# A change to a kernel

A Trainium2 kernel in Tile for eight cores. Each change is traced through the code before it is run; then its result is given, and at the end why.

## The inputs

From the reference program:

~~~python
kernel_name = 'mk_adj_ffn_d1_adj_r2_23b90b'
~~~

The reference program's inputs, by name, type and shape, before any split over the cores:

~~~text
x: bfloat16 [3327, 128]
adj: bfloat16 [3327, 3327]
L0_gnn_gat_W: bfloat16 [3, 128, 128]
L0_gnn_gat_a: bfloat16 [3, 256, 1]
L0_gnn_edge_Wih: bfloat16 [384, 128]
L0_gnn_edge_Whh: bfloat16 [384, 128]
L0_gnn_edge_bih: bfloat16 [384]
L0_gnn_edge_bhh: bfloat16 [384]
L0_gnn_node_Wih: bfloat16 [384, 128]
L0_gnn_node_Whh: bfloat16 [384, 128]
L0_gnn_node_bih: bfloat16 [384]
L0_gnn_node_bhh: bfloat16 [384]
L0_ffn_Wr: bfloat16 [128, 8]
L0_ffn_br: bfloat16 [8]
L0_ffn_ln_g: bfloat16 [8, 128]
L0_ffn_ln_b: bfloat16 [8, 128]
L0_ffn_W1: bfloat16 [8, 128, 512]
L0_ffn_b1: bfloat16 [8, 512]
L0_ffn_W2: bfloat16 [8, 512, 128]
L0_ffn_b2: bfloat16 [8, 128]
~~~

## The kernel

This version passes the check below. Lines that stand in the diff are not repeated here, as marked.

~~~python
# ... lines 1 to 3 stand in the diff
N = 3327
D = 128
NC = 8
L = 416
Q = 104
KT = 26
NE = 8
H = 512
NH = 3
EPS = 1e-5
HI = 64.0
SEL = 129.0
F32 = mybir.dt.float32
BF = mybir.dt.bfloat16
U32 = mybir.dt.uint32
AF = mybir.ActivationFunctionType
OP = mybir.AluOpType
AX = mybir.AxisListType
# ... lines 22 to 28 stand in the diff
            for h in range(NH):
                c[32 * g + 3 * k + h, 128 + h] = 1.0
# ... lines 31 to 163 stand in the diff
        V.tensor_copy(wa[:], p[:, 0:NH])
        def split3(dst, src, shape, nm):
            r1 = cp.tile(shape, F32, name=nm + "r1")
            V.tensor_copy(dst(0), src)
            V.tensor_tensor(r1[:], src, dst(0), OP.subtract)
            V.tensor_copy(dst(1), r1[:])
# ... lines 170 to 187 stand in the diff
        V.tensor_reduce(gt[:], p[:, 0:9 * KT].rearrange("p (t k h) -> p t h k", k=3, h=NH), AX.X, OP.add)
        gm = cp.tile([128, KT, NH], F32, name="gm")
        V.tensor_tensor(gm[:], mu[:].unsqueeze(2).broadcast_to([128, KT, NH]),
                        cs[:].unsqueeze(1).broadcast_to([128, KT, NH]), OP.mult)
        V.tensor_tensor(gt[:], gt[:], gm[:], OP.subtract)
        V.tensor_tensor(gt[:], gt[:], rs[:].unsqueeze(2).broadcast_to([128, KT, NH]), OP.mult)
        split3(lambda k: Gs[:, :, 3 * k:3 * k + 3], gt[:], [128, KT, NH], "g")
        AT = bp.tile([128, KT, L], BF, name="AT")
        P = bp.tile([128, KT, L], BF, name="P")
        ad = cp.tile([Q, 4, Q], BF, name="ad")
        for T in range(4):
            dsl = A[:, T, bass.ds(pid_v * L + T, Q, 4)]
            V.tensor_tensor(ad[:, T, :], dsl, idb[0:Q, 0:Q], OP.mult)
# ... lines 201 to 223 stand in the diff
        V.tensor_tensor(el[:].rearrange("h (q t) -> h t q", t=4),
                        pu[0:NH, 0:L].rearrange("h (t q) -> h t q", q=Q),
                        e2[:].rearrange("h (t q) -> h t q", q=Q), OP.max)
        ev = cp.tile([128, NH, KT], F32, name="ev")
        with tc.collective(replica_groups=[list(range(NC))], shared_outs=[ev[:]], sems=1) as cc:
            (recv,) = cc.sems
# ... lines 230 to 473 stand in the diff
~~~

## The check

Each version is built for the chip and then run in the instruction-level simulator with its race detector on. The run must end, and the outputs must be finite and agree with the reference within bounds. A version can fail by a data race, a semaphore race, a deadlock, NaN or inf, wrong values, a read of memory that it has not written, or a refusal by the build. The simulator fills memory that was never written with NaN and refuses most reads of bytes that still belong to an earlier tile. Tile gives a tile its slot at its first write; tiles of one tag take their slots in the order in which the code first writes them, while other ready work may be reordered; a deadlock over slots is found when the kernel is built.

## Change 1, to the kernel above

~~~diff
--- before.py
+++ after.py
@@ -1,3 +1,4 @@
+import ml_dtypes
 import numpy as np
 import concourse.bass as bass
 from concourse import mybir
@@ -22,7 +23,7 @@
 def input_shard_spec():
     return {}
 def _consts():
-    c = np.zeros((128, 128 + 12 + 384), np.float32)
+    c = np.zeros((128, 273 + 96), np.float32)
     c[:, :128] = np.eye(128)
     for g in range(4):
         for k in range(3):
@@ -31,133 +32,135 @@
         for h in range(NH):
             c[32 * g + h, 131 + h] = 1.0
             c[32 * g + 3 + h, 134 + h] = 1.0
-    for h in range(NH):
-        c[h, 140 + 128 * h:140 + 128 * (h + 1)] = 1.0
-    return c
+    c[:, 137:265] = np.eye(128)
+    c[127, 137:265] = -1.0
+    c[:, 264] = 0.0
+    c[:, 265:273] = np.arange(8)[None, :]
+    for w in range(2):
+        for T in range(4):
+            for h in range(NH):
+                for g in range(4):
+                    c[32 * g + 3 * w + h, 273 + 12 * (4 * w + T) + 4 * h + T] = 1.0
+    return c.astype(ml_dtypes.bfloat16)
 def kernel(tc, ins, outs):
     nc = tc.nc
     out = outs[0]
     x, adj = ins["x"], ins["adj"]
     V, S, G, T_ = nc.vector, nc.scalar, nc.gpsimd, nc.tensor
     cdram = nc.inline_tensor(_consts(), name="consts_tab")
-    io = np.tile(np.arange(8, dtype=np.float32), (128, 1))
-    iodram = nc.inline_tensor(io, name="iota_tab")
     pid_s = nc.sync.partition_id()
     pid_v = nc.vector.partition_id()
+    HW = L // 2
     with tc.sbuf_pool(name="const", bufs=1) as cp, \
          tc.sbuf_pool(name="big", bufs=1) as bp, \
          tc.sbuf_pool(name="work", bufs=2) as wp, \
          tc.psum_pool(name="ps", bufs=1) as pp:
-        def psum(shape, dt, tag, bufs):
-            return pp.tile(shape, dt, tag=tag, bufs=bufs, name=tag)
-        ct = cp.tile([128, 524], F32, name="ct")
+        def tpt():
+            return pp.tile([128, 1024], BF, tag="tp", bufs=2, name="tp")
+        def mm():
+            return pp.tile([128, 512], F32, tag="mm", bufs=2, name="mm")
+        def big():
+            return pp.tile([128, 2, 512], F32, tag="big", bufs=2, name="big")
+        ct = cp.tile([128, 369], BF, name="ct")
         nc.scalar.dma_start(out=ct[:], in_=cdram[:, :])
-        iot = cp.tile([128, 8], F32, name="iot")
-        nc.scalar.dma_start(out=iot[:], in_=iodram[:, :])
-        xs = bp.tile([128, KT, D], BF, name="xs")
+        xs = bp.tile([128, KT, D], BF, name="xs", tag="xs")
         G.memset(xs[96:128, KT - 1, :], 0.0)
-        nc.scalar.dma_start(out=xs[0:127, :, :].rearrange("p t d -> p (t d)"),
-                            in_=x[0:127 * KT, :].rearrange("(p t) d -> p (t d)", t=KT))
-        nc.scalar.dma_start(out=xs[127:128, 0:KT - 1, :],
-                            in_=x[127 * KT:N, :].rearrange("(p t) d -> p t d", p=1))
+        nc.sync.dma_start(out=xs[0:127, :, :].rearrange("p t d -> p (t d)"),
+                          in_=x[0:127 * KT, :].rearrange("(p t) d -> p (t d)", t=KT))
+        nc.sync.dma_start(out=xs[127:128, 0:KT - 1, :],
+                          in_=x[127 * KT:N, :].rearrange("(p t) d -> p t d", p=1))
         A = bp.tile([Q, 4, N + 1], BF, name="A", tag="A")
         G.memset(A[:, :, N:N + 1], 0.0)
-        xl = cp.tile([Q, 4, D], BF, name="xl")
-        r0 = pid_s * L
-        rl = nc.s_assert_within(nc.sync.snap(r0 + (L - 1) - ((pid_s + 1) // 8)), L - 1, N - 1,
-                                skip_runtime_bounds_check_because="core 7 is the only one whose last row is cut by one")
-        for T in range(4):
-            n = Q if T < 3 else Q - 1
-            nc.sync.dma_start(out=A[0:n, T, 0:N], in_=adj[bass.ds(r0 + T, n, 4), :])
-            if T == 3:
-                nc.sync.dma_start(out=A[Q - 1:Q, T, 0:N], in_=adj[bass.ds(rl, 1), :])
-            nc.sync.dma_start(out=xl[0:n, T, :], in_=x[bass.ds(r0 + T, n, 4), :])
-            if T == 3:
-                nc.sync.dma_start(out=xl[Q - 1:Q, T, :], in_=x[bass.ds(rl, 1), :])
         sm = cp.tile([34, D], BF, name="sm")
+        gw = cp.tile([D, NH, D], BF, name="gw")
+        nc.scalar.dma_start(out=gw[:], in_=ins["L0_gnn_gat_W"][:, :, :].rearrange("h k d -> k h d"))
+        nc.scalar.dma_start(out=sm[28:34, :],
+                            in_=ins["L0_gnn_gat_a"][:, :, :].rearrange("h (k d) o -> (h k) (d o)", d=D))
         nc.scalar.dma_start(out=sm[0:8, :], in_=ins["L0_ffn_ln_g"][:, :])
         nc.scalar.dma_start(out=sm[8:16, :], in_=ins["L0_ffn_ln_b"][:, :])
         for i, k in enumerate(("edge_bih", "edge_bhh", "node_bih", "node_bhh")):
             nc.scalar.dma_start(out=sm[16 + 3 * i:19 + 3 * i, :],
                                 in_=ins["L0_gnn_" + k][:].rearrange("(g d) -> g d", d=D))
-        nc.scalar.dma_start(out=sm[28:34, :],
-                            in_=ins["L0_gnn_gat_a"][:, :, :].rearrange("h (k d) o -> (h k) (d o)", d=D))
-        gw = cp.tile([D, NH, D], BF, name="gw")
-        nc.scalar.dma_start(out=gw[:], in_=ins["L0_gnn_gat_W"][:, :, :].rearrange("h k d -> k h d"))
+        xl = cp.tile([Q, 4, D], BF, name="xl")
+        r0 = pid_s * L
+        rl = nc.s_assert_within(nc.sync.snap(r0 + (L - 1) - ((pid_s + 1) // 8)), L - 1, N - 1,
+                                skip_runtime_bounds_check_because="core 7 is the only one whose last row is cut by one")
+        for T in range(4):
+            n = Q if T < 3 else Q - 8
+            nc.sync.dma_start(out=A[0:n, T, 0:N], in_=adj[bass.ds(r0 + T, n, 4), :])
+            if T == 3:
+                nc.sync.dma_start(out=A[n:Q - 1, T, 0:N], in_=adj[bass.ds(r0 + T + 4 * n, 7, 4), :])
+                nc.sync.dma_start(out=A[Q - 1:Q, T, 0:N], in_=adj[bass.ds(rl, 1), :])
+        nc.sync.dma_start(out=xl[0:96].rearrange("q t d -> q (t d)"),
+                          in_=x[bass.ds(r0, 384), :].rearrange("(q t) d -> q (t d)", t=4))
+        nc.sync.dma_start(out=xl[96:Q - 1].rearrange("q t d -> q (t d)"),
+                          in_=x[bass.ds(r0 + 384, 28), :].rearrange("(q t) d -> q (t d)", t=4))
+        nc.sync.dma_start(out=xl[Q - 1:Q, 0:3, :], in_=x[bass.ds(r0 + 412, 3), :].unsqueeze(0))
+        nc.sync.dma_start(out=xl[Q - 1:Q, 3, :], in_=x[bass.ds(rl, 1), :])
         gru_n = {}
         for k in ("edge_Wih", "edge_Whh", "node_Wih", "node_Whh"):
             gru_n[k] = cp.tile([D, 3, D], BF, name="n_" + k)
-            nc.scalar.dma_start(out=gru_n[k][:], in_=ins["L0_gnn_" + k][:, :].rearrange("(g p) d -> p g d", p=D))
+            nc.sync.dma_start(out=gru_n[k][:], in_=ins["L0_gnn_" + k][:, :].rearrange("(g p) d -> p g d", p=D))
+        b1n = cp.tile([NE, H], BF, name="b1n")
+        nc.sync.dma_start(out=b1n[:], in_=ins["L0_ffn_b1"][:, :])
+        b2 = cp.tile([NE, D], BF, name="b2")
+        nc.sync.dma_start(out=b2[:], in_=ins["L0_ffn_b2"][:, :])
         wr = cp.tile([D, NE], BF, name="wr")
-        nc.scalar.dma_start(out=wr[:], in_=ins["L0_ffn_Wr"][:, :])
+        nc.sync.dma_start(out=wr[:], in_=ins["L0_ffn_Wr"][:, :])
         br = cp.tile([Q, NE], BF, name="br")
-        nc.gpsimd.dma_start(out=br[:], in_=ins["L0_ffn_br"][:].partition_broadcast(Q))
-        b1n = cp.tile([D, NE, 4], BF, name="b1n")
-        nc.gpsimd.dma_start(out=b1n[:], in_=ins["L0_ffn_b1"][:, :].rearrange("e (p c) -> p e c", c=4))
-        b2 = cp.tile([NE, D], BF, name="b2")
-        nc.gpsimd.dma_start(out=b2[:], in_=ins["L0_ffn_b2"][:, :])
+        nc.sync.dma_start(out=br[:], in_=ins["L0_ffn_br"][:].partition_broadcast(Q))
         W1 = bp.tile([D, NE, H], BF, name="W1")
+        W2 = bp.tile([D, NE, 4 * D], BF, name="W2")
         nc.sync.dma_start(out=W1[:], in_=ins["L0_ffn_W1"][:, :, :].rearrange("e d h -> d e h"))
-        W2 = bp.tile([D, NE, 4 * D], BF, name="W2")
         nc.sync.dma_start(out=W2[:], in_=ins["L0_ffn_W2"][:, :, :].rearrange("e (p c) d -> p e (c d)", c=4))
-        idf = ct[:, 0:128]
-        idb = cp.tile([128, 128], BF, name="idb")
-        V.tensor_copy(idb[:], idf)
-        selb = cp.tile([128, 12], BF, name="selb")
-        V.tensor_copy(selb[:], ct[:, 128:140])
-        rowb = cp.tile([NH, 3, 128], BF, name="rowb")
-        V.tensor_copy(rowb[:], ct[0:NH, 140:524].rearrange("p (a b) -> p a b", a=3))
+        idb = ct[:, 0:128]
+        idf = cp.tile([128, 128], F32, name="idf")
+        S.copy(idf[:], ct[:, 0:128])
+        selu = cp.tile([128, NH], F32, name="selu")
+        S.copy(selu[:], ct[:, 128:131])
+        iot = cp.tile([Q, NE], F32, name="iot")
+        S.copy(iot[:], ct[0:Q, 265:273])
+        iot = iot[:]
         onesb = cp.tile([128, 128], BF, name="onesb")
         G.memset(onesb[:], 1.0)
-        onesf = cp.tile([128, 128], F32, name="onesf")
+        onesf = cp.tile([NH, 128], F32, name="onesf")
         G.memset(onesf[:], 1.0)
-        mhalf = cp.tile([128, 32], F32, name="mhalf")
-        G.memset(mhalf[:], -0.5)
+        epsc = cp.tile([128, 2], F32, name="epsc")
+        G.memset(epsc[:, 0:1], EPS)
+        G.memset(epsc[:, 1:2], EPS * EPS)
         Gs = cp.tile([128, KT, 32], BF, name="Gs")
         G.memset(Gs[:], 0.0)
         wS = cp.tile([128, KT, 32], BF, name="wS")
         G.memset(wS[:], 0.0)
-        def mean_rstd(src, parts, n, mu, rstd, nm):
+        def mean_var(src, parts, n, mu, vv, nm):
             st = cp.tile([parts, n, 6], F32, name=nm + "st")
             for t in range(n):
-                V.bn_stats(st[:, t, :], src[:, t, :])
+                V.bn_stats(st[:, t, :], src(t))
             dm = cp.tile([parts, n], F32, name=nm + "dm")
-            vv = cp.tile([parts, n], F32, name=nm + "vv")
-            V.tensor_tensor(mu[:], st[:, :, 1], st[:, :, 4], OP.add)
-            V.tensor_scalar(mu[:], mu[:], 0.5, None, OP.mult)
+            V.tensor_tensor(mu, st[:, :, 1], st[:, :, 4], OP.add)
+            V.tensor_scalar(mu, mu, 0.5, None, OP.mult)
             V.tensor_tensor(dm[:], st[:, :, 1], st[:, :, 4], OP.subtract)
             V.tensor_tensor(dm[:], dm[:], dm[:], OP.mult)
-            V.tensor_tensor(vv[:], st[:, :, 2], st[:, :, 5], OP.add)
-            V.tensor_scalar(vv[:], vv[:], 1.0 / D, None, OP.mult)
-            V.scalar_tensor_tensor(vv[:], dm[:], 0.25, vv[:], OP.mult, OP.add)
-            V.tensor_scalar(rstd[:], vv[:], EPS, None, OP.add)
-            G.tensor_tensor(rstd[:], rstd[:], mhalf[0:parts, 0:n], OP.pow)
-            return vv
+            V.tensor_tensor(vv, st[:, :, 2], st[:, :, 5], OP.add)
+            V.tensor_scalar(dm[:], dm[:], 0.25, None, OP.mult)
+            V.scalar_tensor_tensor(vv, vv, 1.0 / D, dm[:], OP.mult, OP.add)
         mu = cp.tile([128, KT], F32, name="mu")
         rs = cp.tile([128, KT], F32, name="rs")
-        mean_rstd(xs, 128, KT, mu, rs, "a")
-        hs = bp.tile([128, KT, D], BF, name="hs")
-        for t in range(KT):
-            G.tensor_scalar(hs[:, t, :], xs[:, t, :], mu[:, t:t + 1], rs[:, t:t + 1], OP.subtract, OP.mult)
-        p = psum([128, 512], BF, "tp", 1)
+        mean_var(lambda t: xs[:, t, :], 128, KT, mu[:], rs[:], "a")
+        S.activation(rs[:], rs[:], AF.Sqrt, bias=epsc[:, 0:1])
+        V.reciprocal(rs[:], rs[:])
+        p = tpt()
         T_.transpose(p[:, 0:34], sm[:, :], idb[0:34, 0:34])
         smT = cp.tile([128, 34], F32, name="smT")
-        V.tensor_copy(smT[:], p[:, 0:34])
+        S.copy(smT[:], p[:, 0:34])
         smTb = cp.tile([128, 34], BF, name="smTb")
-        V.tensor_copy(smTb[:], p[:, 0:34])
-        p = psum([128, 512], BF, "tp", 1)
+        S.copy(smTb[:], p[:, 0:34])
+        p = tpt()
         for h in range(NH):
-            T_.transpose(p[:, h * D:(h + 1) * D], gw[:, h, :], idb[:, :])
+            T_.transpose(p[:, h * D:(h + 1) * D], gw[:, h, :], idb)
         gwT = cp.tile([D, NH, D], BF, name="gwT")
-        V.tensor_copy(gwT[:].rearrange("p a b -> p (a b)"), p[:, 0:NH * D])
-        gruT = {}
-        for k in ("edge_Wih", "edge_Whh", "node_Wih", "node_Whh"):
-            p = psum([128, 512], BF, "tp", 1)
-            for g in range(3):
-                T_.transpose(p[:, g * D:(g + 1) * D], gru_n[k][:, g, :], idb[:, :])
-            gruT[k] = cp.tile([D, 3, D], BF, name="t_" + k)
-            S.copy(gruT[k][:].rearrange("p a b -> p (a b)"), p[:, 0:3 * D])
-        p = psum([128, 512], F32, "mm", 2)
+        S.copy(gwT[:].rearrange("p a b -> p (a b)"), p[:, 0:NH * D])
+        p = mm()
         for h in range(NH):
             T_.matmul(p[:, h:h + 1], gwT[:, h, :], smTb[:, 28 + 2 * h:29 + 2 * h], start=True, stop=True)
         wa = cp.tile([D, NH], F32, name="wa")
@@ -170,18 +173,18 @@
             V.tensor_tensor(dst(2), r1[:], dst(1), OP.subtract)
         waS = cp.tile([D, 9], BF, name="waS")
         split3(lambda k: waS[:, 3 * k:3 * k + 3], wa[:], [D, NH], "wa")
-        p = psum([128, 512], F32, "mm", 2)
+        p = mm()
         T_.matmul(p[:, 0:9], onesb[:, :], waS[:], start=True, stop=True)
         cs = cp.tile([128, NH], F32, name="cs")
         V.tensor_reduce(cs[:], p[:, 0:9].rearrange("p (k h) -> p h k", h=NH), AX.X, OP.add)
         xT = bp.tile([D, KT, 128], BF, name="xT", tag="xT")
-        for t0 in range(0, KT, 4):
-            n = min(4, KT - t0)
-            p = psum([128, 512], BF, "tp", 1)
+        for t0 in range(0, KT, 8):
+            n = min(8, KT - t0)
+            p = tpt()
             for i in range(n):
-                T_.transpose(p[:, i * 128:(i + 1) * 128], xs[:, t0 + i, :], idb[:, :])
+                T_.transpose(p[:, i * 128:(i + 1) * 128], xs[:, t0 + i, :], idb)
             S.copy(xT[:, t0:t0 + n, :].rearrange("p a b -> p (a b)"), p[:, 0:n * 128])
-        p = psum([128, 512], F32, "mm", 2)
+        p = mm()
         for t in range(KT):
             T_.matmul(p[:, 9 * t:9 * t + 9], xT[:, t, :], waS[:], start=True, stop=True)
         gt = cp.tile([128, KT, NH], F32, name="gt")
@@ -201,23 +204,27 @@
             V.tensor_tensor(dsl, dsl, ad[:, T, :], OP.subtract)
             Ar = A[:, T, :].rearrange("q (p t) -> q t p", t=KT)
             t0 = 0
-            for n in (9, 9, 8):
-                p = psum([128, 9 * Q], BF, "at", 2)
+            for g, n in enumerate((9, 9, 8)):
+                p = tpt()
                 for i in range(n):
                     T_.transpose(p[:, i * Q:(i + 1) * Q], Ar[:, t0 + i, :], idb[0:Q, 0:Q])
                 pv = p[:, 0:n * Q].rearrange("p (t q) -> p t q", q=Q)
-                V.tensor_copy(AT[:, t0:t0 + n, T * Q:(T + 1) * Q], pv)
-                S.activation(P[:, t0:t0 + n, T * Q:(T + 1) * Q], pv, AF.Sign)
+                dst = AT[:, t0:t0 + n, T * Q:(T + 1) * Q]
+                if g == 1:
+                    V.tensor_copy(dst, pv)
+                else:
+                    S.copy(dst, pv)
                 t0 += n
-        ps = psum([128, 512], F32, "mm", 2)
+            V.tensor_scalar(P[:, :, T * Q:(T + 1) * Q], AT[:, :, T * Q:(T + 1) * Q], 0.0, None, OP.is_gt)
+        ps = mm()
         for t in range(KT):
             g = t % 4
             T_.matmul(ps[32 * g:32 * g + 32, 0:L], Gs[:, t, :], P[:, t, :],
                       start=(t < 4), stop=(t >= KT - 4), tile_position=(0, 32 * g), skip_group_check=True)
         us = wp.tile([128, L], F32, name="us")
         V.tensor_copy(us[:], ps[:, 0:L])
-        pu = psum([128, 512], F32, "mm", 2)
-        T_.matmul(pu[0:NH, 0:L], ct[:, 128:131], us[:], start=True, stop=True)
+        pu = mm()
+        T_.matmul(pu[0:NH, 0:L], selu[:], us[:], start=True, stop=True)
         el = cp.tile([NH, L], F32, name="el")
         e2 = cp.tile([NH, L], F32, name="e2")
         V.tensor_scalar(e2[:], pu[0:NH, 0:L], 0.2, None, OP.mult)
@@ -230,244 +237,293 @@
             inc = cc.remote_dma_broadcast_einops(ev[:], el[:], remote_sem=recv,
                                                  repeat="R h (q t) -> S (R q) h t", sizes={"t": KT})
             cc.wait_inc(recv, inc, acquire=[ev[:]])
+        xc = bp.tile([128, D, KT], BF, name="xc")
+        V.tensor_tensor(xc[:], xs[:].rearrange("p t d -> p d t"),
+                        mu[:].unsqueeze(1).broadcast_to([128, D, KT]), OP.subtract)
+        rsb = cp.tile([128, KT], BF, name="rsb")
+        V.tensor_copy(rsb[:], rs[:])
+        hs = bp.tile([128, D, KT], BF, name="hs", tag="xs")
+        V.tensor_tensor(hs[:], xc[:], rsb[:].unsqueeze(1).broadcast_to([128, D, KT]), OP.mult)
         mul = cp.tile([Q, 4], F32, name="mul")
         rsl = cp.tile([Q, 4], F32, name="rsl")
-        mean_rstd(xl, Q, 4, mul, rsl, "l")
+        mean_var(lambda t: xl[:, t, :], Q, 4, mul[:], rsl[:], "l")
+        S.activation(rsl[:], rsl[:], AF.Sqrt, bias=epsc[0:Q, 0:1])
+        V.reciprocal(rsl[:], rsl[:])
         hl = cp.tile([Q, 4, D], F32, name="hl")
         for T in range(4):
             V.tensor_scalar(hl[:, T, :], xl[:, T, :], mul[:, T:T + 1], rsl[:, T:T + 1], OP.subtract, OP.mult)
-        p = psum([128, 512], F32, "mm", 2)
+        p = mm()
         for T in range(4):
             T_.transpose(p[:, T * Q:(T + 1) * Q], hl[:, T, :], idf[0:Q, 0:Q])
         hT = cp.tile([D, L], F32, name="hT")
         hTb = cp.tile([D, L], BF, name="hTb")
-        V.tensor_copy(hT[:], p[:, 0:L])
+        S.copy(hT[:], p[:, 0:L])
         S.copy(hTb[:], p[:, 0:L])
-        p = psum([128, 512], BF, "tp", 1)
+        p = tpt()
         for T in range(4):
             T_.transpose(p[:, T * Q:(T + 1) * Q], xl[:, T, :], idb[0:Q, 0:Q])
         xlT = cp.tile([D, L], BF, name="xlT")
         S.copy(xlT[:], p[:, 0:L])
-        p = psum([128, 512], F32, "mm", 2)
+        p = mm()
         for T in range(4):
             T_.matmul(p[:, T * Q:(T + 1) * Q], onesb[0:Q, :], ad[:, T, :], start=True, stop=True)
         dB = cp.tile([D, L], F32, name="dB")
-        V.tensor_copy(dB[:], p[:, 0:L])
-        bias = cp.tile([D, 12], F32, name="bias")
+        S.copy(dB[:], p[:, 0:L])
+        gruT = {}
+        for k in ("edge_Wih", "edge_Whh", "node_Wih", "node_Whh"):
+            p = tpt()
+            for g in range(3):
+                T_.transpose(p[:, g * D:(g + 1) * D], gru_n[k][:, g, :], idb)
+            gruT[k] = cp.tile([D, 3, D], BF, name="t_" + k)
+            S.copy(gruT[k][:].rearrange("p a b -> p (a b)"), p[:, 0:3 * D])
+        bias = cp.tile([D, 8], F32, name="bias")
         for g, c in ((0, 16), (1, 22)):
             V.tensor_tensor(bias[:, 4 * g:4 * g + 2], smT[:, c:c + 2], smT[:, c + 3:c + 5], OP.add)
             V.tensor_scalar(bias[:, 4 * g:4 * g + 2], bias[:, 4 * g:4 * g + 2], 0.5, None, OP.mult)
             V.tensor_copy(bias[:, 4 * g + 2:4 * g + 3], smT[:, c + 2:c + 3])
             V.tensor_scalar(bias[:, 4 * g + 3:4 * g + 4], smT[:, c + 5:c + 6], 0.5, None, OP.mult)
-        pn = psum([128, 512], F32, "num", 2)
+        pn = mm()
         for t in range(KT):
-            T_.matmul(pn[:, 0:L], hs[:, t, :], AT[:, t, :], start=(t == 0), stop=(t == KT - 1))
+            T_.matmul(pn[:, 0:L], hs[:, :, t], AT[:, t, :], start=(t == 0), stop=(t == KT - 1))
         nsb = cp.tile([D, L], BF, name="nsb")
-        V.tensor_copy(nsb[:], pn[:, 0:L])
+        S.copy(nsb[:], pn[:, 0:L])
         def hn_half(kind, b):
-            p = psum([128, 512], F32, "mm", 2)
+            p = mm()
             T_.matmul(p[:, 0:L], gruT[kind + "_Whh"][:, 2, :], hTb[:], start=True, stop=True)
             hn = cp.tile([D, L], F32, name=kind + "hn")
             S.activation(hn[:], p[:, 0:L], AF.Identity, bias=bias[:, b + 3:b + 4], scale=0.5)
             return hn
-        def gru(kind, b, hn, src):
+        def gru(kind, b, hn, src, c0, cn):
+            cl = slice(c0, c0 + cn)
             tg = []
             for g in range(2):
-                p = psum([128, 512], F32, "mm", 2)
-                T_.matmul(p[:, 0:L], gruT[kind + "_Whh"][:, g, :], hTb[:], start=True, stop=False)
-                T_.matmul(p[:, 0:L], gruT[kind + "_Wih"][:, g, :], src[:], start=False, stop=True)
+                p = mm()
+                T_.matmul(p[:, 0:cn], gruT[kind + "_Whh"][:, g, :], hTb[:, cl], start=True, stop=False)
+                T_.matmul(p[:, 0:cn], gruT[kind + "_Wih"][:, g, :], src, start=False, stop=True)
                 t = wp.tile([D, L], F32, name="gate%d" % g)
-                S.activation(t[:], p[:, 0:L], AF.Tanh, bias=bias[:, b + g:b + g + 1], scale=0.5)
+                S.activation(t[:, 0:cn], p[:, 0:cn], AF.Tanh, bias=bias[:, b + g:b + g + 1], scale=0.5)
                 tg.append(t)
-            p = psum([128, 512], F32, "mm", 2)
-            T_.matmul(p[:, 0:L], gruT[kind + "_Wih"][:, 2, :], src[:], start=True, stop=True)
+            p = mm()
+            T_.matmul(p[:, 0:cn], gruT[kind + "_Wih"][:, 2, :], src, start=True, stop=True)
             rn = wp.tile([D, L], F32, name="rn")
-            V.scalar_tensor_tensor(rn[:], tg[0][:], 1.0, hn[:], OP.add, OP.mult)
-            V.tensor_tensor(rn[:], p[:, 0:L], rn[:], OP.add)
+            V.scalar_tensor_tensor(rn[:, 0:cn], tg[0][:, 0:cn], 1.0, hn[:, cl], OP.add, OP.mult)
+            V.tensor_tensor(rn[:, 0:cn], p[:, 0:cn], rn[:, 0:cn], OP.add)
             n = wp.tile([D, L], F32, name="nn")
-            S.activation(n[:], rn[:], AF.Tanh, bias=bias[:, b + 2:b + 3])
+            S.activation(n[:, 0:cn], rn[:, 0:cn], AF.Tanh, bias=bias[:, b + 2:b + 3])
             q = wp.tile([D, L], F32, name="qq")
-            V.tensor_tensor(q[:], hT[:], n[:], OP.subtract)
-            V.scalar_tensor_tensor(q[:], tg[1][:], 1.0, q[:], OP.add, OP.mult)
+            V.tensor_tensor(q[:, 0:cn], hT[:, cl], n[:, 0:cn], OP.subtract)
+            V.scalar_tensor_tensor(q[:, 0:cn], tg[1][:, 0:cn], 1.0, q[:, 0:cn], OP.add, OP.mult)
             return n, q
-        hn_e = hn_half("edge", 0)
-        hn_n = hn_half("node", 4)
-        n, q = gru("edge", 0, hn_e, nsb)
-        X0 = cp.tile([D, L], F32, name="X0")
-        V.scalar_tensor_tensor(X0[:], q[:], 0.5, n[:], OP.mult, OP.add)
-        V.tensor_tensor(X0[:], X0[:], dB[:], OP.mult)
-        V.tensor_tensor(X0[:], X0[:], xlT[:], OP.add)
         mx = cp.tile([128, NH], F32, name="mx")
         V.tensor_reduce(mx[:], ev[:], AX.X, OP.max)
-        p = psum([128, 512], F32, "mm", 2)
-        T_.transpose(p[0:NH, 0:128], mx[:], idf)
+        p = mm()
+        T_.transpose(p[0:NH, 0:128], mx[:], idf[:])
         mg = cp.tile([NH, 1], F32, name="mg")
         V.tensor_reduce(mg[:], p[0:NH, 0:128], AX.X, OP.max)
         md = cp.tile([NH, NH], F32, name="md")
         V.tensor_scalar(md[:], idf[0:NH, 0:NH], mg[:], None, OP.mult)
-        p = psum([128, 512], F32, "mm", 2)
-        T_.matmul(p[:, 0:NH], onesf[0:NH, :], md[:], start=True, stop=True)
+        p = mm()
+        T_.matmul(p[:, 0:NH], onesf[:], md[:], start=True, stop=True)
         mb = cp.tile([128, NH], F32, name="mb")
         V.tensor_scalar(mb[:], p[:, 0:NH], HI, None, OP.subtract)
         ex = cp.tile([128, 2, NH, KT], F32, name="ex")
         V.tensor_tensor(ex[:, 0], ev[:], mb[:].unsqueeze(2).broadcast_to([128, NH, KT]), OP.subtract)
         V.tensor_scalar(ex[:, 1], ex[:, 0], SEL, HI, OP.add, OP.min)
-        S.activation(wS[:, :, 0:6].rearrange("p t w -> p w t"),
-                     ex[:].rearrange("p a h t -> p (a h) t"), AF.Exp)
-        wf = cp.tile([128, KT, 6], F32, name="wf")
-        V.tensor_copy(wf[:], wS[:, :, 0:6])
-        ps = psum([128, 512], F32, "mm", 2)
+        wE = cp.tile([128, 6, KT], BF, name="wE")
+        S.activation(wE[:], ex[:].rearrange("p a h t -> p (a h) t"), AF.Exp)
+        wR = cp.tile([128, 6, KT], BF, name="wR")
+        V.tensor_tensor(wR[:], wE[:], rs[:].unsqueeze(1).broadcast_to([128, 6, KT]), OP.mult)
+        S.copy(wS[:, :, 0:6].rearrange("p t w -> p w t"), wE[:])
+        whs = []
+        for k in range(2 * NH):
+            w, h = k % 2, k // 2
+            wh = bp.tile([128, D, KT], BF, name="wh%d" % k)
+            V.tensor_tensor(wh[:], xc[:], wR[:, 3 * w + h:3 * w + h + 1, :].broadcast_to([128, D, KT]), OP.mult)
+            whs.append(wh)
+        ps = mm()
         for t in range(KT):
             g = t % 4
             T_.matmul(ps[32 * g:32 * g + 32, 0:L], wS[:, t, :], P[:, t, :],
                       start=(t < 4), stop=(t >= KT - 4), tile_position=(0, 32 * g), skip_group_check=True)
         dsb = cp.tile([128, L], BF, name="dsb")
-        V.tensor_copy(dsb[:], ps[:, 0:L])
-        rr = []
+        S.copy(dsb[:], ps[:, 0:L])
+        p = mm()
         for w in range(2):
-            p = psum([128, 512], F32, "mm", 2)
-            T_.matmul(p[0:NH, 0:L], selb[:, 3 + 3 * w:6 + 3 * w], dsb[:], start=True, stop=True)
-            dd = cp.tile([NH, L], F32, name="dd%d" % w)
-            V.tensor_copy(dd[:], p[0:NH, 0:L])
-            rr.append(dd)
-        sel = cp.tile([NH, L], F32, name="selm")
-        V.tensor_scalar(sel[:], rr[0][:], float(np.exp(HI - SEL)), None, OP.is_ge)
-        rb = []
-        for w in range(2):
-            V.tensor_scalar(rr[w][:], rr[w][:], 3.0, 1e-37, OP.mult, OP.max)
-            V.reciprocal(rr[w][:], rr[w][:])
-            if w == 1:
-                V.tensor_scalar(sel[:], sel[:], -1.0, 1.0, OP.mult, OP.add)
-            b = cp.tile([NH, L], BF, name="rb%d" % w)
-            V.tensor_tensor(b[:], rr[w][:], sel[:], OP.mult)
-            rb.append(b)
-        pe = psum([128, 512], F32, "acc", 1)
-        for k in range(2 * NH):
-            w, h = k % 2, k // 2
-            c = 3 * w + h
-            pr = psum([128, 512], F32, "mm", 2)
-            T_.matmul(pr[:, 0:L], rowb[:, h, :], rb[w][:], start=True, stop=True)
-            rB = wp.tile([D, L], F32, name="rB")
-            S.copy(rB[:], pr[:, 0:L])
-            wh = wp.tile([128, KT, D], BF, name="wh")
-            pn = psum([128, 512], F32, "num", 2)
-            for t in range(KT):
-                if t % 4 == 3:
-                    S.activation(wh[:, t, :], hs[:, t, :], AF.Copy, scale=wf[:, t, c:c + 1])
-                else:
-                    V.tensor_scalar(wh[:, t, :], hs[:, t, :], wf[:, t, c:c + 1], None, OP.mult)
-                T_.matmul(pn[:, 0:L], wh[:, t, :], AT[:, t, :], start=(t == 0), stop=(t == KT - 1))
-            nr = wp.tile([D, L], BF, name="nr")
-            V.tensor_tensor(nr[:], pn[:, 0:L], rB[:], OP.mult)
-            T_.matmul(pe[:, 0:L], gw[:, h, :], nr[:], start=(k == 0), stop=(k == 2 * NH - 1))
-        es = cp.tile([D, L], BF, name="es")
-        V.tensor_copy(es[:], pe[:, 0:L])
-        pb = psum([128, 512], F32, "mm", 2)
+            for T in range(4):
+                T_.matmul(p[0:12, 128 * w:128 * w + Q], ct[:, 273 + 12 * (4 * w + T):285 + 12 * (4 * w + T)],
+                          dsb[:, T * Q:(T + 1) * Q], start=(T == 0), stop=(T == 3))
+        dd = cp.tile([12, 2, Q], F32, name="dd")
+        V.tensor_scalar(dd[:], p[0:12, 0:256].rearrange("p (w q) -> p w q", w=2)[:, :, 0:Q], 3.0, 1e-37, OP.mult, OP.max)
+        sel = cp.tile([12, 2, Q], F32, name="selm")
+        V.tensor_scalar(sel[:, 0], dd[:, 0], 3.0 * float(np.exp(HI - SEL)), None, OP.is_ge)
+        V.tensor_scalar(sel[:, 1], sel[:, 0], -1.0, 1.0, OP.mult, OP.add)
+        V.reciprocal(dd[:], dd[:])
+        rb = cp.tile([12, 2, Q], BF, name="rb")
+        V.tensor_tensor(rb[:], dd[:], sel[:], OP.mult)
+        oh = cp.tile([NE, NE, D], BF, name="oh")
+        G.memset(oh[:], 0.0)
+        V.tensor_copy(oh[:, :, 127], idb[0:NE, 0:NE])
+        W1p = bp.tile([D, NE, H], BF, name="W1p", tag="A")
         for e in range(NE):
-            Wv = W1[:, e, :].rearrange("d (p c) -> d c p", c=4)
-            for c in range(4):
-                T_.matmul(pb[:, 4 * e + c:4 * e + c + 1], Wv[:, c, :], smTb[:, 8 + e:9 + e], start=True, stop=True)
-        b1 = cp.tile([D, NE, 4], F32, name="b1")
-        V.tensor_tensor(b1[:], pb[:, 0:32].rearrange("p (e c) -> p e c", c=4), b1n[:], OP.add)
-        gW1 = bp.tile([D, NE, H], BF, name="gW1", tag="A")
-        for e in range(NE):
-            G.tensor_scalar(gW1[:, e, :], W1[:, e, :], smT[:, e:e + 1], None, OP.mult)
+            Ce = wp.tile([D, D], BF, name="Ce")
+            V.tensor_scalar(Ce[:], ct[:, 137:265], smT[:, e:e + 1], None, OP.mult)
+            V.tensor_copy(Ce[:, 127:128], smTb[:, 8 + e:9 + e])
+            p = mm()
+            T_.matmul(p[:], Ce[:], W1[:, e, :], start=True, stop=False)
+            T_.matmul(p[:], oh[:, e, :], b1n[:], start=False, stop=True)
+            S.copy(W1p[:, e, :], p[:])
         wrf = cp.tile([D, NE], F32, name="wrf")
         V.tensor_copy(wrf[:], wr[:])
-        p = psum([128, 512], F32, "mm", 2)
+        p = mm()
         T_.matmul(p[:, 0:NE], onesb[:, :], wr[:], start=True, stop=True)
         csr = cp.tile([128, NE], F32, name="csr")
         V.tensor_copy(csr[:], p[:, 0:NE])
-        n, q = gru("node", 4, hn_n, es)
-        x1T = cp.tile([D, L], F32, name="x1T")
-        V.scalar_tensor_tensor(x1T[:], q[:], 0.5, n[:], OP.mult, OP.add)
-        V.tensor_tensor(x1T[:], x1T[:], dB[:], OP.mult)
-        V.tensor_tensor(x1T[:], x1T[:], X0[:], OP.add)
-        p = psum([128, 512], F32, "mm", 2)
-        for T in range(4):
-            T_.transpose(p[0:Q, T * D:(T + 1) * D], x1T[:, T * Q:(T + 1) * Q], idf)
-        pl = psum([128, 512], F32, "mm", 2)
-        for T in range(4):
-            T_.matmul(pl[0:Q, T * NE:(T + 1) * NE], x1T[:, T * Q:(T + 1) * Q], wrf[:], start=True, stop=True)
-        x1 = cp.tile([Q, 4, D], F32, name="x1")
-        V.tensor_copy(x1[:].rearrange("q t d -> q (t d)"), p[0:Q, 0:4 * D])
-        mu2 = cp.tile([Q, 4], F32, name="mu2")
-        rs2 = cp.tile([Q, 4], F32, name="rs2")
-        vv = mean_rstd(x1, Q, 4, mu2, rs2, "n")
-        rs3 = cp.tile([Q, 4], F32, name="rs3")
-        V.tensor_scalar(rs3[:], vv[:], 1.0 + EPS, EPS * EPS, OP.mult, OP.add)
-        G.tensor_tensor(rs3[:], rs3[:], mhalf[0:Q, 0:4], OP.pow)
-        xn = cp.tile([Q, 4, D], BF, name="xn")
-        for T in range(4):
-            V.tensor_scalar(xn[:, T, :], x1[:, T, :], mu2[:, T:T + 1], rs3[:, T:T + 1], OP.subtract, OP.mult)
-        p = psum([128, 512], BF, "tp", 1)
-        for T in range(4):
-            T_.transpose(p[:, T * Q:(T + 1) * Q], xn[:, T, :], idb[0:Q, 0:Q])
-        xnT = cp.tile([D, L], BF, name="xnT")
-        V.tensor_copy(xnT[:], p[:, 0:L])
-        lg = cp.tile([Q, 4, NE], F32, name="lg")
-        lm = cp.tile([Q, 4, NE], F32, name="lm")
-        V.tensor_tensor(lm[:], mu2[:].unsqueeze(2).broadcast_to([Q, 4, NE]),
-                        csr[0:Q, :].unsqueeze(1).broadcast_to([Q, 4, NE]), OP.mult)
-        V.tensor_tensor(lg[:], pl[0:Q, 0:4 * NE].rearrange("q (t e) -> q t e", e=NE), lm[:], OP.subtract)
-        V.tensor_tensor(lg[:], lg[:], rs2[:].unsqueeze(2).broadcast_to([Q, 4, NE]), OP.mult)
-        V.tensor_tensor(lg[:], lg[:], br[:].unsqueeze(1).broadcast_to([Q, 4, NE]), OP.add)
-        m8 = cp.tile([Q, 4, 8], F32, name="m8")
-        i8 = cp.tile([Q, 4, 8], U32, name="i8")
-        for T in range(4):
-            V.max(m8[:, T, :], lg[:, T, :])
-            V.max_index(i8[:, T, :], m8[:, T, :], lg[:, T, :])
-        i2 = cp.tile([Q, 4, 2], F32, name="i2")
-        V.tensor_copy(i2[:], i8[:, :, 0:2])
-        w1 = cp.tile([Q, 4], F32, name="w1")
-        w2 = cp.tile([Q, 4], F32, name="w2")
-        V.tensor_tensor(w1[:], m8[:, :, 0], m8[:, :, 1], OP.subtract)
-        S.activation(w1[:], w1[:], AF.Tanh, scale=0.5)
-        V.tensor_scalar(w2[:], w1[:], -0.5, 0.5, OP.mult, OP.add)
-        V.tensor_scalar(w1[:], w1[:], 0.5, 0.5, OP.mult, OP.add)
-        gts = cp.tile([Q, 4, NE], F32, name="gts")
-        gt2 = cp.tile([Q, 4, NE], F32, name="gt2")
-        for wgt, i, dst in ((w1, 0, gts), (w2, 1, gt2)):
-            V.tensor_tensor(dst[:], iot[0:Q, :].unsqueeze(1).broadcast_to([Q, 4, NE]),
-                            i2[:, :, i:i + 1].broadcast_to([Q, 4, NE]), OP.is_equal)
-            V.tensor_tensor(dst[:], dst[:], wgt[:].unsqueeze(2).broadcast_to([Q, 4, NE]), OP.mult)
-        V.tensor_tensor(gts[:], gts[:], gt2[:], OP.add)
-        gb = cp.tile([Q, 4, NE], BF, name="gb")
-        V.tensor_copy(gb[:], gts[:])
-        p = psum([128, 512], BF, "tp", 1)
-        for T in range(4):
-            T_.transpose(p[0:NE, T * Q:(T + 1) * Q], gb[:, T, :], idb[0:Q, 0:Q])
-        gT = cp.tile([NE, L], BF, name="gT")
-        V.tensor_copy(gT[:], p[0:NE, 0:L])
-        p = psum([128, 512], F32, "mm", 2)
-        for T in range(4):
-            T_.matmul(p[0:Q, T * D:(T + 1) * D], gT[:, T * Q:(T + 1) * Q], b2[:], start=True, stop=True)
-        acc = cp.tile([Q, 4, D], F32, name="acco")
-        V.tensor_tensor(acc[:].rearrange("q t d -> q (t d)"), p[0:Q, 0:4 * D],
-                        x1[:].rearrange("q t d -> q (t d)"), OP.add)
-        mine = cp.tile([Q, 4, D], BF, name="mine")
-        for e in range(NE):
-            Wv = gW1[:, e, :].rearrange("d (p c) -> d c p", c=4)
-            ge = wp.tile([D, 4, L], BF, name="ge")
-            for c in range(4):
-                p = psum([128, 512], F32, "num", 2)
-                T_.matmul(p[:, 0:L], Wv[:, c, :], xnT[:], start=True, stop=True)
-                S.activation(ge[:, c, :], p[:, 0:L], AF.Gelu, bias=b1[:, e, c:c + 1])
-            py = psum([128, 512], F32, "mm", 2)
-            for T in range(4):
+        hn_e = hn_half("edge", 0)
+        hn_n = hn_half("node", 4)
+        n, q = gru("edge", 0, hn_e, nsb[:], 0, L)
+        X0 = cp.tile([D, L], F32, name="X0")
+        V.scalar_tensor_tensor(X0[:], q[:], 0.5, n[:], OP.mult, OP.add)
+        V.tensor_tensor(X0[:], X0[:], dB[:], OP.mult)
+        V.tensor_tensor(X0[:], X0[:], xlT[:], OP.add)
+        def attention(hf):
+            c0 = hf * HW
+            nrs = []
+            for h in range(NH):
+                pr = mm()
+                for w in range(2):
+                    for i in range(2):
+                        k = 4 * h + 2 * hf + i
+                        T_.matmul(pr[:, w * HW + i * Q:w * HW + (i + 1) * Q],
+                                  idb[0:12, k:k + 1].broadcast_to([12, 128]), rb[:, w, :], start=True, stop=True)
+                rB = wp.tile([D, 2, HW], F32, name="rB")
+                S.copy(rB[:].rearrange("p w n -> p (w n)"), pr[:, 0:2 * HW])
+                pn = big()
+                for w in range(2):
+                    for t in range(KT):
+                        T_.matmul(pn[:, w, 0:HW], whs[2 * h + w][:, :, t], AT[:, t, c0:c0 + HW],
+                                  start=(t == 0), stop=(t == KT - 1))
+                nr = wp.tile([D, 2, HW], BF, name="nr%d" % h)
+                V.tensor_tensor(nr[:], pn[:, :, 0:HW], rB[:], OP.mult)
+                nrs.append(nr)
+            pe = mm()
+            for h in range(NH):
+                for w in range(2):
+                    T_.matmul(pe[:, 0:HW], gw[:, h, :], nrs[h][:, w, :],
+                              start=(h + w == 0), stop=(h == NH - 1 and w == 1))
+            es = wp.tile([D, HW], BF, name="es")
+            V.tensor_copy(es[:], pe[:, 0:HW])
+            return es
+        def middle(hf, es):
+            c0 = hf * HW
+            cl = slice(c0, c0 + HW)
+            n, q = gru("node", 4, hn_n, es[:], c0, HW)
+            x1T = wp.tile([D, HW], F32, name="x1T")
+            V.scalar_tensor_tensor(x1T[:], q[:, 0:HW], 0.5, n[:, 0:HW], OP.mult, OP.add)
+            V.tensor_tensor(x1T[:], x1T[:], dB[:, cl], OP.mult)
+            V.tensor_tensor(x1T[:], x1T[:], X0[:, cl], OP.add)
+            p = mm()
+            for i in range(2):
+                T_.transpose(p[0:Q, i * D:(i + 1) * D], x1T[:, i * Q:(i + 1) * Q], idf[:])
+            x1 = wp.tile([Q, 2, D], F32, name="x1")
+            S.copy(x1[:].rearrange("q t d -> q (t d)"), p[0:Q, 0:2 * D])
+            pl = mm()
+            for i in range(2):
+                T_.matmul(pl[0:Q, i * NE:(i + 1) * NE], x1T[:, i * Q:(i + 1) * Q], wrf[:], start=True, stop=True)
+            mu2 = cp.tile([Q, 2], F32, name="mu2_%d" % hf)
+            vv = cp.tile([Q, 2, 2], F32, name="vv_%d" % hf)
+            mean_var(lambda t: x1[:, t, :], Q, 2, mu2[:], vv[:, :, 0], "n%d" % hf)
+            V.tensor_scalar(vv[:, :, 1], vv[:, :, 0], 1.0 + EPS, EPS * EPS, OP.mult, OP.add)
+            V.tensor_scalar(vv[:, :, 0], vv[:, :, 0], EPS, None, OP.add)
+            S.activation(vv[:], vv[:], AF.Sqrt)
+            V.reciprocal(vv[:], vv[:])
+            xn = wp.tile([Q, 2, D], BF, name="xn")
+            G.memset(xn[:, :, D - 1:D], 1.0)
+            for i in range(2):
+                V.tensor_scalar(xn[:, i, 0:D - 1], x1[:, i, 0:D - 1], mu2[:, i:i + 1], vv[:, i, 1:2], OP.subtract, OP.mult)
+            p = tpt()
+            for i in range(2):
+                T_.transpose(p[:, i * Q:(i + 1) * Q], xn[:, i, :], idb[0:Q, 0:Q])
+            xnT = wp.tile([D, HW], BF, name="xnT")
+            S.copy(xnT[:], p[:, 0:HW])
+            sh = [Q, 2, NE]
+            lg = wp.tile(sh, F32, name="lg")
+            lm = wp.tile(sh, F32, name="lm")
+            V.tensor_tensor(lm[:], mu2[:].unsqueeze(2).broadcast_to(sh), csr[0:Q, :].unsqueeze(1).broadcast_to(sh), OP.mult)
+            V.tensor_tensor(lg[:], pl[0:Q, 0:2 * NE].rearrange("q (t e) -> q t e", e=NE), lm[:], OP.subtract)
+            V.tensor_tensor(lg[:], lg[:], vv[:, :, 0:1].broadcast_to(sh), OP.mult)
+            V.tensor_tensor(lg[:], lg[:], br[:].unsqueeze(1).broadcast_to(sh), OP.add)
+            m8 = wp.tile([Q, 2, 8], F32, name="m8")
+            i8 = wp.tile([Q, 2, 8], U32, name="i8")
+            for i in range(2):
+                V.max(m8[:, i, :], lg[:, i, :])
+                V.max_index(i8[:, i, :], m8[:, i, :], lg[:, i, :])
+            i2 = wp.tile([Q, 2, 2], F32, name="i2")
+            V.tensor_copy(i2[:], i8[:, :, 0:2])
+            ww = wp.tile([Q, 2, 2], F32, name="ww")
+            V.tensor_tensor(ww[:, :, 0], m8[:, :, 0], m8[:, :, 1], OP.subtract)
+            S.activation(ww[:, :, 0], ww[:, :, 0], AF.Tanh, scale=0.5)
+            V.tensor_scalar(ww[:, :, 1], ww[:, :, 0], -0.5, 0.5, OP.mult, OP.add)
+            V.tensor_scalar(ww[:, :, 0], ww[:, :, 0], 0.5, 0.5, OP.mult, OP.add)
+            gts = wp.tile(sh, F32, name="gts")
+            gt2 = wp.tile(sh, F32, name="gt2")
+            for i, dst in ((0, gts), (1, gt2)):
+                V.tensor_tensor(dst[:], iot.unsqueeze(1).broadcast_to(sh), i2[:, :, i:i + 1].broadcast_to(sh), OP.is_equal)
+                V.tensor_tensor(dst[:], dst[:], ww[:, :, i:i + 1].broadcast_to(sh), OP.mult)
+            V.tensor_tensor(gts[:], gts[:], gt2[:], OP.add)
+            gb = wp.tile(sh, BF, name="gb")
+            V.tensor_copy(gb[:], gts[:])
+            p = tpt()
+            for i in range(2):
+                T_.transpose(p[0:NE, i * Q:(i + 1) * Q], gb[:, i, :], idb[0:Q, 0:Q])
+            gT = wp.tile([NE, HW], BF, name="gT")
+            V.tensor_copy(gT[:], p[0:NE, 0:HW])
+            p = mm()
+            for i in range(2):
+                T_.matmul(p[0:Q, i * D:(i + 1) * D], gT[:, i * Q:(i + 1) * Q], b2[:], start=True, stop=True)
+            acc = wp.tile([Q, 2, D], F32, name="acco")
+            V.tensor_tensor(acc[:].rearrange("q t d -> q (t d)"), p[0:Q, 0:2 * D],
+                            x1[:].rearrange("q t d -> q (t d)"), OP.add)
+            return xnT, gts, acc
+        def experts(hf, xnT, gts, acc):
+            mine = cp.tile([Q, 2, D], BF, name="mine%d" % hf)
+            for e in range(NE):
+                Wv = W1p[:, e, :].rearrange("d (p c) -> d c p", c=4)
+                ge = wp.tile([D, 4, HW], BF, name="ge")
+                p = big()
                 for c in range(4):
-                    T_.matmul(py[0:Q, T * D:(T + 1) * D], ge[:, c, T * Q:(T + 1) * Q],
-                              W2[:, e, c * D:(c + 1) * D], start=(c == 0), stop=(c == 3))
-            for T in range(4):
-                dst = mine if e == NE - 1 else acc
-                V.scalar_tensor_tensor(dst[:, T, :], py[0:Q, T * D:(T + 1) * D], gts[:, T, e:e + 1],
-                                       acc[:, T, :], OP.mult, OP.add)
-        every = bp.tile([Q, NC, 4 * D], BF, name="every", tag="xT")
-        with tc.collective(replica_groups=[list(range(NC))], shared_outs=[every[:]], sems=1) as cc:
-            (recv,) = cc.sems
-            inc = cc.remote_dma_broadcast_einops(every[:], mine[:].rearrange("q t d -> q (t d)"), remote_sem=recv,
-                                                 repeat="R q f -> S q R f")
-            cc.wait_inc(recv, inc, acquire=[every[:]])
-        nc.sync.dma_start(out=out[0:7 * L, :].rearrange("(r q t) d -> q r (t d)", q=Q, t=4), in_=every[:, 0:7, :])
-        nc.scalar.dma_start(out=out[7 * L:N - 3, :].rearrange("(q t) d -> q (t d)", t=4), in_=every[0:Q - 1, 7, :])
-        nc.scalar.dma_start(out=out[N - 3:N, :].rearrange("(q t) d -> q (t d)", q=1), in_=every[Q - 1:Q, 7, 0:3 * D])
+                    o = (c % 2) * HW
+                    T_.matmul(p[:, c // 2, o:o + HW], Wv[:, c, :], xnT[:], start=True, stop=True)
+                S.activation(ge[:].rearrange("p (a b) n -> p a (b n)", a=2), p[:, :, 0:2 * HW], AF.Gelu)
+                py = mm()
+                for i in range(2):
+                    for c in range(4):
+                        T_.matmul(py[0:Q, i * D:(i + 1) * D], ge[:, c, i * Q:(i + 1) * Q],
+                                  W2[:, e, c * D:(c + 1) * D], start=(c == 0), stop=(c == 3))
+                for i in range(2):
+                    dst = mine if e == NE - 1 else acc
+                    V.scalar_tensor_tensor(dst[:, i, :], py[0:Q, i * D:(i + 1) * D], gts[:, i, e:e + 1],
+                                           acc[:, i, :], OP.mult, OP.add)
+            return mine
+        ov = out[0:7 * L, :].rearrange("(r q t) d -> q r (t d)", q=Q, t=4)
+        ov7 = out[7 * L:N - 3, :].rearrange("(q t) d -> q (t d)", t=4)
+        ove = out[N - 3:N, :].rearrange("(q t) d -> q (t d)", q=1)
+        def deliver(hf, mine):
+            every = bp.tile([Q, NC, 2 * D], BF, name="every%d" % hf)
+            with tc.collective(replica_groups=[list(range(NC))], shared_outs=[every[:]], sems=1) as cc:
+                (recv,) = cc.sems
+                inc = cc.remote_dma_broadcast_einops(every[:], mine[:].rearrange("q t d -> q (t d)"), remote_sem=recv,
+                                                     repeat="R q f -> S q R f")
+                cc.wait_inc(recv, inc, acquire=[every[:]])
+            cs_ = slice(hf * 2 * D, (hf + 1) * 2 * D)
+            nc.sync.dma_start(out=ov[:, :, cs_], in_=every[:, 0:7, :])
+            nc.scalar.dma_start(out=ov7[:, cs_], in_=every[0:Q - 1, 7, :])
+            w = 2 * D if hf == 0 else D
+            nc.scalar.dma_start(out=ove[:, hf * 2 * D:hf * 2 * D + w], in_=every[Q - 1:Q, 7, 0:w])
+        es0 = attention(0)
+        m0 = middle(0, es0)
+        es1 = attention(1)
+        f0 = experts(0, *m0)
+        deliver(0, f0)
+        m1 = middle(1, es1)
+        f1 = experts(1, *m1)
+        deliver(1, f1)
~~~

### Trace

1. Hunks in order.
- `_consts`: width 524 to 369, stored as bf16. It gains a centring matrix (137:265), an iota (265:273) and twelve-wide selectors (273:369).
- Pools: PSUM now has the tags `tp`, `mm` and `big`, two slots each. `ct` is bf16 and `iodram` is gone.
- Loads: `xs` gets `tag="xs"`, the queues are rearranged, and the `A` and `xl` loads are split differently. `b1n` becomes [8, 512].
- Statistics: `mean_var` with Sqrt and reciprocal replaces the `pow`.
- Transposes: groups of eight for `xT`, and 9, 9, 8 for `AT`. `P` now comes from `is_gt`.
- Attention: new `xc`, `hs` under tag `xs`, and `wh0` to `wh5` in `bp`.
- Denominators: one [12, 2, 104] layout.
- FFN: `W1p` under tag `A`, with the LN bias folded into row 127.
- Tail: work in two halves, with `every0` and `every1` and two collectives.

2. Constants. The largest selector start is 273 + 12·7 = 357 and its slice ends at 369, equal to the width. For w=1, T=3, h=2, g=3 the row is 96+3+2 = 101 and the column is 357+8+3 = 368, inside. The values 0, 1, -1 and 0..7 are exact in bf16. Row 127 of the centring block is -1 for output columns 0..126, and column 264 is zeroed and later replaced by `V.tensor_copy(Ce[:, 127:128], smTb[:, 8 + e:9 + e])`. With `xn[:, :, D - 1:D]` set to 1, the expert product carries the bias. The missing 128th normalised value is minus the sum of the other 127, which the -1 row supplies. This algebra holds.

3. PSUM. `tpt` is 1024 bf16 = 2048 bytes, one bank; two slots take 2 banks. `mm` is 512 fp32, one bank, two slots, 2 banks. `big` is [2, 512] fp32, two banks, two slots, 4 banks. The total is 8, which equals the Trainium skill's eight banks per partition. The `AT` transpose groups use up to 9·104 = 936 of 1024 columns, and the `xT` groups 8·128 = 1024. Each attention matmul into `pn` or `pe` writes 208 fp32 inside one bank, and the expert matmuls into `big` write 0:208 or 208:416 of a bank.

4. Row loads. For T=3, n is 96. The second piece starts at r0+3+384 with 7 rows and fills partitions 96..102; `rl` fills 103. On core 7, r0 = 2912, so that piece ends at 2912+3+384+24 = 3323, below 3327. `xl[96:Q - 1]` takes 28 rows = 7·4, and the last row uses 412..414 plus `rl`; 2912+414 = 3326. All rows are written and in bounds.

5. Can the new SBUF tiles fit? The growth is large, so the total is formed in bytes per partition. A pool holds one slot set per tag. Are tags the names here? In the passing code `hn_half` makes two live tiles in `cp` with `bufs=1` through one variable, `hn`, told apart only by `name=kind + "hn"`. A shared single slot would not let both live. So, likely, distinct names without a `tag=` are distinct tags.

Pool `bp`, `bufs=1`:
- `xs` (with `hs`): 26·128·2 = 6656.
- `A` (with `W1p`): 4·3328·2 = 26624; sum 33280.
- `W1` and `W2`: 8192 each; sum 49664.
- `xT`: 6656; no other tile uses its tag now; sum 56320.
- `AT` and `P`: 26·416·2 = 21632 each; sum 99584.
- `xc`: 6656; sum 106240.
- `wh0` to `wh5`: 6·6656 = 39936; sum 146176.
- `every0` and `every1`: 8·256·2 = 4096 each; sum 154368.

6. Pool `wp`, `bufs=2`. `us`, `gate0`, `gate1`, `rn`, `nn`, `qq` are [.., 416] fp32, 1664 each, 9984. `rB` is 1664, `nr0` to `nr2` 2496, `ge` 1664, `x1` and `acco` 1024 each, `x1T` 832, `xn` 512, `xnT`, `gT`, `es` 416 each, `Ce` 256. The routing tiles come to about 480. The sum is 21184, and two slots give 42368.

Running total: 196736. The Trainium skill gives 224 KiB per partition on trn2, about 208 KiB or 212992 after the descriptor scratch. That leaves about 16200 for `cp`.

7. Pool `cp`, rounding to 32 bytes.
- `ct` 768, `sm` 256, `gw` 768, `xl` 1024, `gru_n` 3072, `b1n` 1024, `b2` 256: 7168.
- `idf` 512, `onesb` 256, `onesf` 512, `Gs` and `wS` 3328, small ones 160: 11936.
- First statistics, `smT`, `smTb`, `gwT`, `wa` group: 14112; `gt`, `gm`, remainder: 15072; `ad` 832: 15904.
- `el` and `e2` 3328: 19232, already past step 6's about 16200.
- `hl` 2048, `hT` 1664, `hTb` and `xlT` 1664, `dB` 1664, `gruT` 3072, `nsb` 832, the two `hn` tiles 3328, `X0` 1664, `oh` 2048, and the denominator, exponent and remaining tiles bring it to about 43500.

The total is about 240300, some 27000 above 212992 and still about 10900 above the full 229376 of SRAM. No 5 KiB closeness arises.

8. Is the counting method too strict? The same count on the code before the change gives `bp` 107776 (with `every` in the `xT` tag at 8192), `wp` 2·22464 = 44928 and `cp` about 57600: roughly 210300, just under 212992. The method therefore agrees with a kernel that builds. The change drops about 14000 from `cp` and 2500 from `wp`, but adds 46592 in `bp`, chiefly the six `wh` tiles and `xc`.

Could lifetimes save it? Only `hs` over `xs` and `W1p` over `A` name a shared tag. All six `wh` tiles live until `attention(1)`, alongside `xc` until the last is written. `xT`, `P`, `el` and the rest keep their own tags, and all pools are open in one `with`.

9. Remaining places, briefly. `hs` over `xs` waits for the reads of `xs` by statistics, transposes and `xc`; all of those are written before it. `W1p` over `A` comes after the `AT` transposes. `rb` rows 4h+T match `idb[0:12, k:k+1]` with k = 4h+2hf+i. In `deliver` each half uses its own `every` and its own collective. No second fault appears in these.

10. Weighing. Arithmetic and indices close; SBUF does not. The space shortfall is independent of schedule and is met when the pools are laid out, before anything runs. The forecast is a build refusal for lack of SBUF, with the remaining doubt on whether the allocator overlays tags of finished tiles.

Verdict before the run: the build refuses it (chance of passing: 10 in 100).

### Result

The version was refused by the build.

~~~text
ValueError: Not enough space for pool "work" with 41.375 kb per partition, max_allocated=0 in MemoryType.SB. There was 14.5625 kb per partition left
Pool allocated at kernel.py:68
~~~

## Trying a fix

Steps 5 to 8 found this. The refused pool "work" of 41.375 kb is step 6's 42368 bytes; 14.5625 kb is what "const" and "big" leave, so 26.8125 kb is missing. Dead slots `A` and `xT` can hold five `wh` tiles, and `W1p` can move over `P`.

~~~diff
--- before.py
+++ after.py
@@ -197,5 +197,5 @@
         split3(lambda k: Gs[:, :, 3 * k:3 * k + 3], gt[:], [128, KT, NH], "g")
         AT = bp.tile([128, KT, L], BF, name="AT")
-        P = bp.tile([128, KT, L], BF, name="P")
+        P = bp.tile([128, KT, L], BF, name="P", tag="P")
         ad = cp.tile([Q, 4, Q], BF, name="ad")
         for T in range(4):
@@ -336,8 +336,13 @@
         S.copy(wS[:, :, 0:6].rearrange("p t w -> p w t"), wE[:])
         whs = []
+        whA = bp.tile([128, 4, D, KT], BF, name="whA", tag="A")
         for k in range(2 * NH):
             w, h = k % 2, k // 2
-            wh = bp.tile([128, D, KT], BF, name="wh%d" % k)
-            V.tensor_tensor(wh[:], xc[:], wR[:, 3 * w + h:3 * w + h + 1, :].broadcast_to([128, D, KT]), OP.mult)
+            if k < 4:
+                wh = whA[:, k, :, :]
+            else:
+                wt = bp.tile([128, D, KT], BF, name="wh%d" % k, tag="xT" if k == 4 else "wh5")
+                wh = wt[:]
+            V.tensor_tensor(wh, xc[:], wR[:, 3 * w + h:3 * w + h + 1, :].broadcast_to([128, D, KT]), OP.mult)
             whs.append(wh)
         ps = mm()
@@ -364,5 +369,5 @@
         G.memset(oh[:], 0.0)
         V.tensor_copy(oh[:, :, 127], idb[0:NE, 0:NE])
-        W1p = bp.tile([D, NE, H], BF, name="W1p", tag="A")
+        W1p = bp.tile([D, NE, H], BF, name="W1p", tag="P")
         for e in range(NE):
             Ce = wp.tile([D, D], BF, name="Ce")
~~~

Five `wh` tiles of 6656 bytes leave the sum, 32.5 kb, so 47.0625 kb should remain for the 41.375 kb pool. The last reads of `A`, `xT` and `P` all stand before the first writes of their successors, so no cycle over slots is expected. The `receive` buffers `every0` and `every1` keep their own slots. The remaining risk is a second fault hidden by the refusal, in the many rewritten parts or in the bf16 rounding of `xc` and `wR`. Chance of passing: 80 in 100.

The patched version passed the check.

The pass confirms that 33280 bytes leave `big`, more than the pool lacked, and that no slot deadlock or second fault follows; it was not run on a chip. The patch cures the fault. It gives up overlap: `W1p` now waits for the matmuls that read `P`, and `wh0` to `wh4` take over used slots.

## Why change 1 failed

The rule, from the pool code and the refusal, is that every tag of an open pool reserves its `bufs` slots at once, whether or not its tiles live together. Before the change the scaled copies shared two `wh` slots in `work`, and `every` reused the `xT` slot; six names in `big` and two `every` names ended that. The reuse is sound because `A`, `xT` and `P` are read for the last time before their successors' first writes.

On a chip. The build refuses this version, so no program exists and nothing reaches a chip.

The trace in hindsight. Steps 5 to 7 decided it. The 154368 for `bp` recounts exactly. With it, the space left implies about 43600 for `cp`, beside step 7's "about 43500", and about 240300 in all, beside its "about 240300".

Step 5 inferred from the two `hn` tiles that distinct names without a `tag=` are distinct tags, and the result agrees. It also settles step 10's doubt "whether the allocator overlays tags of finished tiles": it does not.

Step 9's "No second fault" is supported by the patched version, which keeps the selectors, the centring matrix, the row loads and the collectives. Its point on `W1p` over `A` was not what passed: there `W1p` lies over `P`, and four `wh` tiles over `A`.

To carry over. When a change adds tags or enlarges tiles, add up each pool over its tags, each tag as `bufs` times the bytes per partition of its largest tile. Where the sum does not fit, give tiles with disjoint lifetimes a shared `tag=`, since tiles of different tags here do not overlay.
